# A change to a kernel

A Trainium2 kernel in Tile. Each change is traced through the code before it is run; then its result is given, and at the end why.

## The inputs

From the reference program:

~~~python
kernel_name = 'mk_xattn_seq_d1_seqx_r2_da25b8'
~~~

The reference program's inputs, by name, type and shape:

~~~text
x: float32 [4, 2048, 512]
ctx_1024: float32 [4, 77, 512]
mask_BxSxS2_bk1: bool [4, 2048, 77]
L0_xattn_wq: float32 [512, 512]
L0_xattn_wk: float32 [512, 512]
L0_xattn_wv: float32 [512, 512]
L0_xattn_wo: float32 [512, 512]
L0_xattn_gamma: float32 [512]
L0_xattn_beta: float32 [512]
~~~

## The kernel

This version passes the check below.

~~~python
import contextlib
from contextlib import ExitStack
import concourse.bass as bass
import concourse.tile as tile
from concourse import mybir
from concourse._compat import with_exitstack
F32 = mybir.dt.float32
F32R = mybir.dt.float32r
BF16 = mybir.dt.bfloat16
U8 = mybir.dt.uint8
AF = mybir.ActivationFunctionType
ALU = mybir.AluOpType
AX = mybir.AxisListType
PSUM = bass.MemoryType.PSUM
P = 128
D = 512
H = 16
HD = 32
NK = 77
TAIL_K = 19
NK2 = NK + TAIL_K
NP = H // 2
PW = 160
GH = 4
NG = H // GH
HEADS = [GH * g + j for j in range(GH) for g in range(NG)]
NC_D = D // P
BLK = 256
GRP = 2 * BLK
PLACES = []
for b in range(4):
    cuts = sorted({0, NK - TAIL_K, NK} | {k for k in range(NK) if (b * NK + k) % P == 0})
    for k0, k1 in zip(cuts, cuts[1:]):
        PLACES += [(b, k0, k1, a) for a in ((None,) if k0 < NK - TAIL_K else (0, 1))]
MASKED = -3.38e38
EPS = 1.0e-5
WARM = 9
SR = 64
NPB = 3
KSCALE = 1.0 / HD**0.5
LATE = 48
LAST = 56
ORDER = """
R1 R0 R3 E l0 l2 C2 C0 C1 C3 g5 M4.4 A0 M0.1 M12.4 A1 M1.3 A3 M8.4 K2 A2 H2 J3 p i3 g4 J1 K0 i2 S0 I2 j2 S1 T0.1
e0.1 T0.2 H0 T0.0 j3 e0.0 T1.0 T0.3 e0.2 T1.1 Q4 T1.2 e0.3 F0 T1.3 I0 e1.2 r0 n0 S2 q4 e1.0 S3 T2.3 T2.0 Q7 i5 T2.1
e1.3 F2 j5 T2.2 t0 e1.1 Q6 i4 F1 g7 r1 Y1 e2.0 F3 L1 n1 T3.2 Q5 x1 T3.1 e2.1 q6 T3.3 e3.3 j4 t1 B0 e3.2 T3.0 P0.4s
q7 x2 e2.3 q5 P0.7s S4 D0 P0.5s e3.0 S6 P0.10s T4.3 P0.0s G0 B2 e3.1 R2 T4.0 g6 P0.2s e4.3 r3 P0.8s G3 n3 P0.11s B1
e2.2 D2 P0.6s T4.1 T4.2 e4.1 G2 r2 Q8 i7 t3 x11 n2 P0.3s e4.2 P0.9s T6.0 P0.1s T6.2 e4.0 j7 x0 Q9 T6.3 Z13.s t2
e6.0 Z0.s G1 e6.3 S5 r4 P1.0s T6.1 n4 P1.7s q8 Q10 e6.2 T5.3 P1.6s T5.0 P1.10s e6.1 T5.2 P1.3s T5.1 P1.5s i6 S7 t4
P1.1s Z1.s e5.3 Q11 j6 P1.11s T7.2 P1.9s e7.2 T7.3 Z2.s q9 P1.8s r6 e7.3 D1 Q13 n6 P1.4s T7.0 P1.2s T7.1 e7.0 g9
q10 x3 e7.1 Z12.s V0 q13 g8 q11 Z11.s a0.0 r7 e5.0 t6 V1 Z10.s n7 Z7.s e5.1 b0.0 S9 N t7 a1.1 Q12 e5.2 b1.1 P3.9s
a1.0 P3.5s r5 T9.0 n5 P3.11s e9.0 Q14 b1.0 P3.3s T9.2 Z8.s e9.2 T9.1 P3.2s T9.3 P3.4s e9.3 t5 Y0 S8 P3.10s a0.1 O2
P3.7s q12 i9 T8.1 P3.0s T8.0 e9.1 P2.3s T8.3 P3.8s q14 Z9.s e8.0 O3 T8.2 P3.1s b0.1 P3.6s e8.3 +2 Z5.s r9 P2.0s n9
e8.2 S10 +3 P2.7s S11 P2.2s T10.0 e8.1 s2 P2.9s O1 j9 s3 T10.3 e10.3 r8 T10.1 v1 g10 Q15 +1 e10.1 Z4.s t9 n8 P2.6s
k2 x6 T10.2 P2.11s e10.0 V3 f2 t8 i8 T11.3 P4.11s O0 e11.3 T11.2 P2.4s j8 q15 P4.9s a3.0 T11.0 P2.8s k3 T11.1 P2.1s
a3.1 S12 w2 e10.2 M16.4 P2.5s b3.1 Q19 +0 P4.6s e11.1 r10 P4.5s T12.2 n10 P2.10s b3.0 e11.2 T12.0 P4.10s O6 s0
P4.7s i10 f3 P4.8s s1 P4.0s e11.0 q19 T12.3 S13 e12.2 t10 v0 w3 V2 P4.3s r11 x7 T13.2 a2.0 n11 e13.2 P4.1s T13.1 O7
Z6.s +6 P4.4s T12.1 a2.1 k1 b2.0 P4.2s b2.1 e12.0 Z3.s f1 t11 O4 x4 x5 e12.3 g11 s6 P5.5s e12.1 j10 T13.3 P5.0s O5
T13.0 x13 k0 P5.10s r12 +7 e13.3 f0 +4 s7 S14 e13.1 +5 V4 T14.1 e13.0 v3 w0 T14.0 P5.8s T14.3 S15 n12 a4.1 P5.6s s5
e14.0 P5.3s Q17 r13 s4 P5.1s k7 T14.2 x9 v2 P5.11s t12 e14.3 P5.2s n13 Q18 P5.9s i11 T15.2 w1 q17 k4 P5.7s b4.1 k5
j11 a4.0 Q16 q18 e14.2 t13 x8 f5 e14.1 b4.0 P6.4s O9 q16 P5.4s k6 T15.1 T15.3 f7 T15.0 e15.0 O8 +9 s9 e15.3 f4 w7
P6.6s e15.2 P6.7s S16 +8 r14 V5 T16.1 e16.1 n14 w4 T16.2 w5 T16.0 x10 e16.2 S17 s8 P6.10s P6.0s t14 Q21 v4 a5.1
P6.11s e15.1 P6.1s f6 b5.1 P6.5s T17.0 a5.0 P6.9s T16.3 Q20 e16.3 g12 r15 T17.2 P6.3s n15 b5.0 e16.0 P6.8s q21
P6.2s T17.3 O11 e17.0 x15 T17.1 x12 r16 M20.4 w6 k9 q20 t15 k8 f9 O10 i12 +11 e17.3 s11 n16 w9 e17.2 P7.10s S18 +10
P7.5s V6 T18.1 e18.1 P7.9s j12 T18.0 x14 T18.2 P7.2s a6.0 S19 s10 e18.2 P7.3s t16 P7.6s Q23 v5 e17.1 P7.8s P7.1s
T18.3 f8 P7.4s T19.0 a6.1 e18.3 P7.7s T19.3 Q22 P7.0s T19.2 e19.3 g13 r17 b6.1 n17 P7.11s b6.0 x17 k11 O13 q22
e18.0 T19.1 f11 t17 e19.2 O12 q23 P8.7s e19.0 r18 +13 w11 n18 w8 s13 k10 P8.2s i13 P8.11s S20 +12 P8.0s j13 V7
T20.1 g14 e20.1 T20.2 P8.3s T20.0 P8.9s e20.2 S21 s12 x16 P8.5s t18 Q25 v6 a7.1 P8.10s e19.1 P8.6s f10 b7.1 P8.4s
T20.3 a7.0 P8.1s T21.0 Q24 e21.0 P8.8s T21.2 x19 b7.0 e20.3 r19 T21.1 n19 T21.3 O15 e20.0 q25 M24.4 k13 r20 t19 k12
f13 O14 i14 +15 e21.3 s15 n20 q24 w13 e21.2 w10 S22 +14 P9.10s V8 T22.1 e22.1 P9.9s j14 T22.0 x18 T22.2 P9.5s a8.0
S23 s14 e22.2 P9.2s t20 P9.3s Q26 v7 P9.7s e21.1 P9.4s T22.3 f12 P9.6s T23.2 a8.1 e22.3 P9.1s b8.0 Q27 P9.8s b8.1
r21 P9.11s T23.3 n21 e23.3 P9.0s T23.0 g15 k15 O17 e22.0 t21 f15 e23.2 q26 P10.4s O16 T23.1 x21 e23.0 +17 P10.7s
q27 P10.5s s17 k14 P10.11s r22 P10.3s i15 S24 +16 n22 P10.10s V9 T24.1 e24.1 g16 T24.2 w15 T24.0 P10.6s j15 e24.2
S25 s16 P10.1s P10.9s t22 Q29 a9.1 P10.2s e23.1 v8 w12 T24.3 P10.8s T25.0 a9.0 f14 P10.0s e24.3 T25.3 Q28 x23 b9.1
r23 e24.0 b9.0 q29 n23 T25.1 e25.0 O19 T25.2 x20 k17 M28.4 k16 f17 r24 t23 i16 O18 e25.3 +19 P11.2s s19 n24 w17
e25.2 q28 w14 S26 +18 P11.10s V10 T26.1 P11.4s j16 T26.0 P11.8s a10.0 T26.2 P11.6s e26.1 S27 s18 x22 P11.7s t24 Q30
v9 e26.2 P11.5s P11.11s f16 T26.3 e25.1 g17 b10.0 P11.9s T27.2 Q31 P11.1s a10.1 T27.0 e26.3 P11.3s r25 T27.3 n25
P11.0s q30 e27.3 x25 b10.1 O21 T27.1 k19 t25 e26.0 f19 q31 P12.7s e27.2 O20 r26 w16 +21 P12.1s s21 e27.0 n26 w19 L2
P12.5s k18 S28 +20 P12.9s i17 V11 T28.1 g18 e28.1 T28.2 P12.10s j17 T28.0 P12.11s S29 s20 e28.2 P12.0s P12.6s t26
Q33 v10 P12.4s a11.1 e27.1 P12.2s f18 b11.1 P12.3s T29.0 a11.0 T28.3 Q32 e28.3 P12.8s r27 T29.2 x24 n27 b11.0 e28.0
T29.1 q33 O23 k20 T29.3 e29.0 M32.4 q32 r28 t27 k21 O22 i18 f21 +23 P13.10s e29.3 s23 x27 w18 e29.2 S30 +22 n28 w21
P13.5s V12 T30.1 e30.1 P13.9s T30.0 P13.6s T30.2 j18 a12.0 S31 x26 s22 e30.2 P13.2s T30.3 Q34 P13.3s t28 e29.1
P13.1s v11 P13.4s a12.1 T31.0 P13.7s f20 e30.3 T31.3 Q35 P13.11s T31.2 g19 e31.3 r29 P13.8s b12.1 P13.0s b12.0 n29
k23 q34 O25 T31.1 e30.0 f23 t29 e31.2 O24 +25 e31.0 P14.4s s25 x29 w20 k22 r30 q35 n30 P14.2s i19 S32 g20 +24
P14.7s V13 T32.1 e32.1 P14.10s j19 T32.2 P14.9s T32.0 e32.2 w23 S33 s24 P14.11s t30 Q37 P14.3s a13.1 v12 e31.1 x28
P14.5s T32.3 f22 b13.1 a13.0 P14.6s e32.3 T33.0 Q36 P14.1s r31 T33.2 P14.8s e32.0 q37 n31 P14.0s b13.0 x31 T33.1
e33.0 O27 T33.3 M36.4 k25 t31 k24 f25 e33.3 O26 q36 P15.1s r32 P15.6s +27 i20 w22 s27 n32 w25 e33.2 P15.10s S34 +26
e33.1 V14 x30 T34.1 j20 P15.11s T34.0 a14.0 P15.2s T34.2 e34.1 S35 P15.4s s26 P15.8s t32 Q38 v13 e34.2 P15.5s g21
f24 T34.3 a14.1 P15.0s e34.3 T35.3 P15.9s b14.0 Q39 P15.7s b14.1 e35.3 P15.3s T35.2 r33 T35.0 n33 k27 q38 e34.0 O29
T35.1 e35.2 f27 t33 e35.0 O28 q39 P16.4s r34 x33 +29 n34 k26 g22 s29 P16.11s i21 P16.7s S36 +28 w27 j21 V15 T36.1
P16.5s e36.1 T36.2 w24 T36.0 P16.1s e36.2 S37 s28 P16.6s f26 P16.10s t34 Q41 a15.1 e35.1 P16.8s T36.3 P16.0s v14
T37.1 a15.0 P16.9s e36.3 T37.0 P16.2s Q40 b15.1 x32 r35 e36.0 P16.3s b15.0 n35 T37.3 e37.0 O31 r36 q41 T37.2 k29
M40.4 k28 t35 f29 i22 O30 +31 P17.10s e37.3 s31 x35 n36 w26 q40 e37.2 w29 S38 +30 P17.5s V16 P17.9s T38.1 e38.1 j22
T38.0 x34 T38.2 P17.2s a16.0 S39 s30 e38.2 P17.3s t36 P17.6s Q42 v15 P17.8s e37.1 P17.1s f28 T38.3 P17.7s T39.0
a16.1 e38.3 P17.4s T39.3 Q43 P17.0s T39.2 g23 e39.3 r37 b16.1 n37 P17.11s b16.0 T39.1 k31 O33 q42 e38.0 f31 t37
e39.2 q43 P18.4s O32 r38 x37 +33 e39.0 n38 g24 s33 P18.7s k30 P18.6s i23 S40 P18.5s +32 P18.2s j23 V17 T40.1 e40.1
P18.1s T40.2 P18.11s T40.0 e40.2 w28 S41 s32 P18.10s t38 Q45 v16 a17.1 P18.8s e39.1 w31 f30 b17.1 P18.9s T41.0
a17.0 P18.3s T40.3 Q44 e40.3 r39 T41.2 x39 n39 b17.0 e40.0 P18.0s T41.1 q45 x36 O35 e41.0 T41.3 w30 M44.4 r40 k33
t39 k32 f33 O34 i24 +35 s35 e41.3 q44 n40 w33 e41.2 P19.10s S42 +34 P19.5s V18 T42.1 e42.1 P19.9s j24 T42.0 x38
T42.2 P19.2s a18.0 S43 s34 e42.2 P19.3s t40 P19.6s Q46 v17 e41.1 P19.8s P19.1s T42.3 f32 P19.4s T43.0 a18.1 e42.3
P19.7s T43.3 Q47 P19.0s T43.2 e43.3 g25 r41 b18.1 n41 P19.11s b18.0 x41 q46 k35 O37 T43.1 e42.0 f35 t41 e43.2 q47
P20.7s O36 r42 w32 +37 e43.0 n42 P20.1s s37 L3 k34 w35 i25 P20.5s S44 +36 P20.9s j25 V19 T44.1 e44.1 P20.10s T44.2
P20.11s T44.0 P20.4s e44.2 S45 s36 P20.6s t42 g26 Q49 v18 a19.1 P20.8s e43.1 P20.2s f34 b19.1 P20.3s T45.0 a19.0
x43 T44.3 Q48 e44.3 P20.0s r43 T45.2 x40 n43 b19.0 e44.0 w34 T45.1 q49 O39 e45.0 T45.3 M48.4 t43 k37 k36 f37 O38
r44 e45.3 +39 s39 e45.2 q48 n44 w37 P21.10s S46 i26 +38 P21.5s V20 T46.1 e46.1 P21.4s j26 T46.0 P21.9s T46.2 a20.0
x42 S47 s38 e46.2 P21.2s t44 P21.6s Q50 v19 e45.1 P21.3s P21.8s T46.3 f36 P21.1s T47.0 a20.1 e46.3 P21.7s T47.3 Q51
P21.0s T47.2 k39 g27 r45 b20.1 n45 P21.11s e47.3 b20.0 x45 q50 O41 T47.1 e46.0 f39 t45 e47.2 q51 P22.7s O40 r46
P22.6s +41 e47.0 n46 P22.11s s41 P22.9s k38 P22.1s i27 S48 +40 w36 P22.4s j27 V21 T48.1 e48.1 P22.2s T48.2 P22.5s
T48.0 e48.2 g28 S49 s40 w39 t46 Q53 P22.3s v20 a21.1 e47.1 P22.8s f38 P22.10s b21.1 T49.0 P22.0s a21.0 T48.3 x47
Q52 e48.3 r47 T49.2 n47 b21.0 x44 e48.0 T49.1 w38 q53 O43 e49.0 T49.3 M52.4 r48 k41 t47 i28 f41 O42 +43 k40 s43
e49.3 q52 n48 w41 e49.2 P23.10s S50 +42 P23.5s V22 T50.1 e50.1 P23.9s j28 T50.0 x46 s42 P23.2s a22.0 S51 T50.2
P23.3s e50.2 t48 P23.6s Q54 v21 P23.8s a22.1 P23.1s e49.1 T50.3 f40 P23.4s T51.3 P23.7s T51.2 e50.3 Q55 P23.0s
b22.0 r49 g29 T51.1 e51.3 n49 P23.11s b22.1 x49 q54 k43 O45 e50.0 f43 t49 e51.2 P24.10s r50 T51.0 O44 P24.7s q55
e51.0 n50 w40 +45 P24.1s s45 i29 P24.3s S52 P24.11s +44 k42 j29 P24.9s V23 e51.1 T52.1 P24.8s T52.2 x58 T52.0 a23.0
P24.5s f42 S53 e52.0 t50 x56 P24.0s Q58 e52.1 T52.3 g31 r51 P24.2s T53.3 n51 e52.2 x62 T53.1 x60 Q57 q58 P24.6s
e53.1 b23.0 P24.4s t51 w43 e52.3 T53.2 S54 P25.4s a23.1 T53.0 P25.1s Q59 T54.2 P25.9s e54.2 T54.1 g30 b23.1 e53.0
r52 T54.3 P25.0s n52 Q56 T54.0 w42 e54.3 s44 x55 P25.10s q57 v22 e53.2 P25.2s t52 P25.8s S55 P25.3g e53.3 P25.7s
M56.4 V24 T55.3 e54.0 T55.2 M60.4 P25.6s O47 r53 T55.0 a24.0 n53 i31 q56 P25.11s b24.0 P25.5s e54.1 q59 x59 T55.1
j31 S56 i30 t53 X49 a24.1 k44 r54 P26.0s O46 T56.2 P26.10g e55.3 P26.11s b24.1 n54 +47 x51 T56.3 e55.2 P26.9s T56.0
P26.3s O49 P26.4g +46 x48 e55.1 j30 t54 P26.1s e55.0 s47 S57 f44 s49 e56.0 V25 T56.1 r55 s46 a25.0 e56.3 T57.0 O48
n55 w44 T57.2 P26.5s e57.2 y49 P26.2s P26.7g t55 a25.1 x50 Q61 P26.6g e56.2 P26.8g b25.0 v23 P27.4s e56.1 T57.1
P27.0s T57.3 u49 P27.6s b25.1 S58 e57.3 P27.1g +48 P27.3g Q62 T58.3 P27.8g e57.0 T58.1 P27.10g P27.2g r56 T58.2
e57.1 n56 T58.0 s48 V26 k47 r57 q62 e58.2 P27.11g t56 u48 S59 e58.0 n57 Q60 T59.3 T59.2 e58.3 T59.1 z49 a26.1 y48
a26.0 X51 w49 k45 z48 P27.5s Q63 e58.1 t57 f45 e59.2 q60 P28.0s r58 P27.7s T59.0 O51 e59.1 P28.2g P27.9s b26.0 n58
q61 P28.1s b26.1 e59.3 x54 q63 w48 S60 s51 k46 P28.7g P28.6g T60.1 e59.0 O50 P28.3g T60.3 P28.10g T60.2 e60.3
P28.4g x52 T60.0 u51 P28.11s t58 e60.1 S61 P28.5s P28.9s V27 r59 T61.1 e60.2 w45 n59 T61.2 y51 a27.0 O52 a27.1 +50
e60.0 t59 e61.2 T61.3 P29.8s P29.4g X55 P29.1g +52 x53 f47 e61.3 T61.0 P28.8s S62 r60 P29.10s b27.1 X54 e61.1 T62.3
T62.2 O53 n60 w47 T62.0 e61.0 P29.11s b27.0 T62.1 P29.6s e62.1 r61 P29.2s s50 n61 O55 P29.9s t60 e62.3 x57 P29.5a
+53 P29.0g t61 e62.0 P29.7g S63 f46 V28 s53 a28.0 T63.0 T63.1 P30.0s a28.1 O54 u50 s55 P30.9a P30.8s P29.3g P30.4a
P30.11s y50 P30.5g e62.2 P30.10s T63.3 u53 P30.6s b28.0 X57 P30.3g b28.1 P30.7a P30.2s O56 r62 e63.3 y55 P30.1s n62
s52 e63.0 T63.2 s54 u52 O57 e63.1 +56 t62 e63.2 y53 V29 z50 h63.0 z53 a29.0 m63.0 h63.1 s56 V30 a29.1 U62.9s U62.4a
b29.0 w53 U62.5g U62.3a y52 U62.1s X59 a30.0 b29.1 m63.1 w50 U62.10a s57 U62.8s O58 a30.1 U62.6s b30.0 u57 U62.0a
t63 U62.7s u55 x63 u54 U62.2s b30.1 U63.1a O60 U63.0s U63.7g y57 U62.11a x61 z52 +58 w52 z51 U63.11s s58 O59 w46
U63.4s +60 u58 y54 U63.8g y58 u56 s60 X62 U63.3g z54 W62 s59 u60 w54 U63.2s c62 U63.6g O61 y60 U63.5a U63.10g y56
U63.9a u59 y59 d62 z59 O62 z60 z57 z58 +61 z56 W63 s62 w56 c63 w51 X63 s61 u62 w57 d63 O63 u61 w58 y62 z55 y61 w55
z62 z61 s63 w61 w59 u63 y63 w62 z63 w60 w63
"""
SLOTS = {
    "mm": (
        "5012367450123457602315476023715420136754323016547341561502347165342176524731065234275631027345014326"
        "0157432065105417026354701352761043526710576340215734610532746015237426031752463107412506347152063572"
        "0416352076342157063412573216054372601537614205371642605134726013540627351046723542701635420175460327"
        "1456302750341267504137524603157264037465102374516370524617302546521074365207147213051263743615702543"
        "7621530647214063736074251672406735261062345062450732450762"
    ),
    "q": "1010101010101010",
    "xth": "10101010101010101",
    "xtl": "10101010101010101",
    "xtf": "010101010101010101010101010101",
    "PT": "1010101010101010101010101010101010",
    "B": "0101011010101010101010101010101010",
    "AH": "1010010101010101010101010101010101",
    "AL": "1010010101010101010101010101010101",
    "o": "765401237654314526014536702145637021546307215463072145637025321",
    "nm": "0120102101201201201201201201201201201201201201201201201201201201",
    "sum": "0120102101201201201201201201201201201201201201201201201201201201",
    "ri": "0120120120120120120120120120120120120120120120120120120120120120",
    "st": "0120120120120120120120120120120120120120120120120120120120120120",
    "mv": "012012012012012012012012",
    "rn": "012010210210210210210210",
    "mb": "0101",
    "m8": "0000",
}
@with_exitstack
def xattn_layernorm(
    ctx: ExitStack,
    tc: tile.TileContext,
    x: bass.AP,
    xT: bass.AP,
    xT0: bass.AP,
    ctxT: bass.AP,
    mask: bass.AP,
    wq: bass.AP,
    wk: bass.AP,
    wv: bass.AP,
    wo: bass.AP,
    gamma: bass.AP,
    beta: bass.AP,
    out: bass.AP,
):
    nc = tc.nc
    NB = mask.shape[0]
    TPB = mask.shape[2]
    NT = NB * TPB
    NBLK = NT // 2
    ctx.enter_context(tc.manual_schedule())
    const = ctx.enter_context(tc.tile_pool(name="const", bufs=1))
    sb = ctx.enter_context(tc.tile_pool(name="sb", bufs=1))
    tiny = ctx.enter_context(tc.tile_pool(name="tiny", bufs=1))
    ps = ctx.enter_context(tc.tile_pool(name="ps", bufs=1, space=PSUM))
    slots = {tag: iter(places) for tag, places in SLOTS.items()}
    def buf(shape, dtype, tag, name):
        pool = tiny if shape[-1] <= H else sb
        return pool.tile(shape, dtype, tag=tag + next(slots[tag]), name=name)
    def once(held, key, shape, dtype, tag):
        if key not in held:
            held[key] = buf(shape, dtype, tag, f"{tag}_{key}")
        return held[key]
    def bank(name):
        return ps.tile([P, 512], F32, tag="mm" + next(slots["mm"]), name=name)
    const.tile([P, 96], F32, name="pad")
    wqh = const.tile([P, NC_D, D], F32R, name="wqh")
    wql = const.tile([P, NC_D, D], F32R, name="wql")
    woh = const.tile([P, NC_D, D], F32R, name="woh")
    wol = const.tile([P, NC_D, D], F32R, name="wol")
    kct = const.tile([P, NG, NB, NK2], F32, name="kct")
    vsb = const.tile([NK2, NB, 2, D // 2], F32, name="vsb")
    gam = const.tile([P, D], F32, name="gam")
    bet = const.tile([P, D], F32, name="bet")
    small = const.tile([P, 128], F32, name="small")
    ident = const.tile([P, D // 2], F32, name="ident")
    warm = ident.bitcast(BF16)
    ident = ident[:, :P]
    mhalf, mneg, gates, eps = small[:, 0:2], small[:, 2:4], small[:, 4:5], small[:, 6:8]
    pbuf = [const.tile([P, NP, PW], F32, name=f"pbuf{i}") for i in range(NPB)]
    stage_a = buf([P, 2, NC_D, D], F32, "PT", name="stage_a")
    stage_b = buf([P, 2, NC_D, D], F32, "PT", name="stage_b")
    ctx_f = buf([P, NC_D, NB * NK2], F32, "B", name="ctx_f")
    ctx_h = buf([P, NC_D, NB * NK2], F32R, "B", name="ctx_h")
    wvh = [buf([P, D], F32R, "o", name=f"wvh{c}") for c in range(NC_D)]
    wv2 = [buf([P, 2, D], F32R, t, name=f"wvl{t}") for t in ("AH", "AL")]
    wvl = [wv2[c // 2][:, c % 2] for c in range(NC_D)]
    ctx_2 = [buf([P, 2, NB * NK2], F32R, t, name=f"ctx_l{t}") for t in ("AH", "AL")]
    ctx_s = [[ctx_h[:, c, : NB * NK], ctx_2[c // 2][:, c % 2, : NB * NK]] for c in range(NC_D)]
    def wview(w, c):
        return w[c * P : (c + 1) * P, :]
    def split(hi, lo, src):
        nc.scalar.copy(hi, src)
        nc.vector.tensor_tensor(lo, src, hi.bitcast(F32), ALU.subtract)
    def keys_of(h):
        return slice(TAIL_K, NK2) if h % 2 == 0 else slice(0, NK)
    fx, xh, xl, qd, qp, pts, m8s, mbs = {}, {}, {}, {}, {}, {}, {}, {}
    scs, nmax, sums, bts, ahs, als, pas = {}, {}, {}, {}, {}, {}, {}
    od, pos, mvs, rns, vd, ris, parts = {}, {}, {}, {}, {}, {}, {}
    ends, tmps = {}, {}
    pe_words = [w for w in ORDER.split() if w[0] in "HBQSVWXO"]
    def load_xT(g, c):
        fx[g, c] = buf([P, 2, GRP], F32, "xtf", name=f"xtf_{g}_{c}")
        nc.sync.dma_start(fx[g, c], xT[g, :, c : c + 2])
    def cast_xT(g, c):
        nc.scalar.copy(once(xh, g, [P, NC_D, GRP], F32R, "xth")[:, c : c + 2], fx[g, c])
    def split_xT(g, c):
        l = once(xl, g, [P, NC_D, GRP], F32R, "xtl")
        nc.gpsimd.tensor_tensor(l[:, c : c + 2], fx.pop((g, c)), xh[g][:, c : c + 2].bitcast(F32), ALU.subtract)
    def q_rows(pq, m, g, rs):
        n = 0
        for c in range(NC_D):
            for w, r in ((wqh, xh), (wqh, xl), (wql, xh)):
                nc.tensor.matmul(pq, w[:, c, m * P : (m + 1) * P], r[g][:, c, rs], start=(n == 0), stop=(n == 11))
                n += 1
    def q_visit(g, m):
        pq = qp[g, m] = bank(f"pq_{g}_{m}")
        if g:
            q_rows(pq, m, g, slice(0, GRP))
        else:
            for i in range(2):
                q_rows(pq[:, i * BLK : (i + 1) * BLK], m + i, 0, slice(BLK, GRP))
    def q_evac(g, m):
        pq = qp.pop((g, m))
        if g:
            nc.vector.tensor_copy(once(qd, g, [P, NG, GRP], F32, "q")[:, m, :], pq)
        else:
            nc.vector.tensor_copy(qd[0][:, m : m + 2, BLK:], pq.rearrange("p (m r) -> p m r", m=2))
    def keys_part(pks, m, cs):
        for c in cs:
            n = 0
            for w, i in ((woh, 0), (woh, 1), (wol, 0)):
                nc.tensor.matmul(
                    pks[m][:, : NB * NK],
                    w[:, c, m * P : (m + 1) * P],
                    ctx_s[c][i],
                    start=(c == 0 and n == 0),
                    stop=(c == NC_D - 1 and n == 2),
                )
                n += 1
    def keys_evac(m, eng):
        pk = pks[m][:, : NB * NK].rearrange("p (b k) -> p b k", b=NB)
        for dst, src in ((kct[:, m, :, TAIL_K:], pk), (kct[:, m, :, :TAIL_K], pk[:, :, NK - TAIL_K :])):
            if eng is nc.scalar:
                eng.activation(dst, src, AF.Copy, scale=KSCALE)
            else:
                eng.tensor_scalar(dst, src, KSCALE, None, ALU.mult)
    def value_zeros():
        for a, z0 in ((0, 64), (1, 32), (1, 64)):
            nc.gpsimd.memset(vsb[z0 : z0 + 32, :, a], 0.0)
    def values(g):
        pv = vd[g] = bank(f"pv_{g}")
        rows = slice(g * P, min(g * P + P, NB * NK))
        n = 0
        for c in range(NC_D):
            for i, v in ((0, wvh), (0, wvl), (1, wvh)):
                nc.tensor.matmul(pv[: rows.stop - rows.start], ctx_s[c][i][:, rows], v[c], start=(n == 0), stop=(n == 11))
                n += 1
    def values_evac(g, eng):
        rows = min(P, NB * NK - g * P)
        vr = vd[g, 1] = buf([P, D], F32, "o", name=f"v_{g}")
        if eng is nc.scalar:
            eng.copy(vr[:rows], vd.pop(g)[:rows])
        else:
            eng.tensor_copy(vr[:rows], vd.pop(g)[:rows])
    def place(n, queue):
        b, k0, k1, cols = PLACES[n]
        g, r0 = divmod(b * NK + k0, P)
        src = vd[g, 1][r0 : r0 + k1 - k0].rearrange("p (a d) -> p a d", a=2)
        a = slice(0, 2) if cols is None else slice(cols, cols + 1)
        z0 = k0 + TAIL_K if cols == 1 else k0
        queue.dma_start(vsb[z0 : z0 + k1 - k0, b, a], src[:, a])
    def load_wv(c):
        nc.sync.dma_start(stage_b[:, 0, c], wview(wv, c))
    def cast_wv(c):
        nc.gpsimd.dma_start(wvh[c], wview(wv, c))
    def gate():
        nc.gpsimd.tensor_copy(gates, stage_a[:, 1, NC_D - 1, D - 1 :])
    def split_wv(c):
        nc.vector.tensor_tensor(wvl[c], stage_b[:, 0, c], wvh[c].bitcast(F32), ALU.subtract)
    def load_wo(c):
        nc.sync.dma_start(stage_b[:, 1, c], wview(wo, c))
    def cast_wo():
        nc.gpsimd.dma_start(woh, wo.rearrange("(c p) e -> p c e", p=P))
    def load_affine(i):
        nc.sync.dma_start((gam, bet)[i], (gamma, beta)[i].to_broadcast((P, D)))
    def split_wo(c):
        nc.vector.tensor_tensor(wol[:, c], stage_b[:, 1, c], woh[:, c].bitcast(F32), ALU.subtract)
    def idents():
        nc.gpsimd.memset(ident, 0.0)
        nc.gpsimd.affine_select(ident, ident, [[-1, P]], ALU.not_equal, 1.0, base=0, channel_multiplier=1)
    def load_mask(b):
        m8s[b] = buf([P, TPB, NK2], U8, "m8", f"m8_{b}")
        nc.sync.dma_start(m8s[b], mask[b])
    def mask_bias(t, n):
        b, t0 = divmod(t, TPB)
        ts = slice(t0, t0 + n)
        mb = once(mbs, b, [P, TPB, NK2], BF16, "mb")
        nc.vector.tensor_scalar(mb[:, ts], m8s[b][:, ts], MASKED, None, ALU.mult)
    def early_waits(mm, t):
        after = pe_words[pe_words.index(f"S{t}") + 1]
        for part in parts[int(after[1:])] if after[0] == "V" else ():
            info = mybir.DependencyInfo(mybir.DependencyClass.Sync, mybir.DependencyReason.DATA)
            tc.add_manual_dep(mm.ins, part.ins.name, info, reason="values' product waits ahead of the scores")
    def scores(t):
        qs, first = qd[t // 4], True
        rs = slice((t % 4) * P, (t % 4) * P + P)
        sc = scs[t] = [bank(f"sc_{t}_{j}") for j in range(GH)]
        for g in range(NG):
            for r0 in range(0, P, SR):
                for j in range(GH):
                    q = slice(HD * j, HD * (j + 1))
                    mm = nc.tensor.matmul(
                        sc[j][r0 : r0 + SR, g * NK : (g + 1) * NK],
                        qs[q, g, rs.start + r0 : rs.start + r0 + SR],
                        kct[q, g, t // TPB, keys_of(j)],
                        start=True,
                        stop=True,
                    )
                    if first:
                        early_waits(mm, t)
                    first = False
    def maxima(t, lo, hi):
        pb = pbuf[t % NPB]
        mb = mbs[t // TPB]
        nm = once(nmax, t, [P, H], F32, "nm")
        for h in HEADS[lo:hi]:
            g, j = divmod(h, GH)
            nc.vector.tensor_tensor_reduce(
                pb[:, h // 2, (h % 2) * NK : (h % 2 + 1) * NK],
                scs[t][j][:, g * NK : (g + 1) * NK],
                mb[:, t % TPB, keys_of(h)],
                -1.0,
                3.0e38,
                ALU.add,
                ALU.min,
                accum_out=nm[:, h : h + 1],
            )
    def exps(t, lo, hi):
        pb = pbuf[t % NPB]
        sm = once(sums, t, [P, H], F32, "sum")
        for h in HEADS[lo:hi]:
            nc.scalar.activation(
                pb[:, h // 2, (h % 2) * NK : (h % 2 + 1) * NK],
                pb[:, h // 2, (h % 2) * NK : (h % 2 + 1) * NK],
                AF.Exp,
                bias=nmax[t][:, h : h + 1],
                scale=-1.0,
                accum_out=sm[:, h : h + 1],
            )
    def recip(t):
        nc.vector.reciprocal(once(ris, t, [P, H], F32, "ri"), sums[t])
    def normalise(t):
        pv = pbuf[t % NPB][:, :, : 2 * NK].rearrange("p q (a k) -> p q a k", a=2)
        rv = ris[t].rearrange("p (q a) -> p q a", a=2)[:, :, :, None]
        nc.gpsimd.tensor_tensor(pv, pv, rv.to_broadcast((P, NP, 2, NK)), ALU.mult)
    def half_view(ap, r):
        return ap.rearrange("p (g r a) -> p g r a", r=2, a=2)[:, :, r]
    def recip_half(t, r):
        nc.vector.reciprocal(half_view(once(ris, t, [P, H], F32, "ri"), r), half_view(sums[t], r))
    def normalise_half(t, r):
        pv = pbuf[t % NPB].rearrange("p (g r) w -> p g r w", r=2)[:, :, r, : 2 * NK]
        pv = pv.rearrange("p g (a k) -> p g a k", a=2)
        rv = half_view(ris[t], r)[:, :, :, None]
        nc.gpsimd.tensor_tensor(pv, pv, rv.to_broadcast((P, NG, 2, NK)), ALU.mult)
    def transp(t):
        b, tt = divmod(t, 2)
        bt = once(bts, b, [P, 5, 2 * NP * 32], F32, "B")
        if b < NBLK - 1:
            bt = bt.rearrange("p c (q t r) -> p c q t r", q=NP, t=2)[:, :, :, tt, :]
        else:
            bt = bt.rearrange("p c (t q r) -> p c q t r", q=NP, t=2)[:, :, :, tt, :]
        nc.vector.transpose(
            bt.rearrange("p c q r -> p q c r"),
            pbuf[t % NPB].rearrange("p q (c r) -> p q c r", c=5),
        )
    def regroup_part(b, n, queue, cols=slice(0, 2 * NP * 32)):
        pt = once(pts, b, [P, 4, 2, 2 * NP * 32], F32, "PT")
        c, i = divmod(n, 4)
        bt = bts[b][32 * i : 32 * i + 32, :, cols]
        src = bt[:, 2:3].to_broadcast((32, 2, cols.stop - cols.start)) if c == 2 else bt[:, c : c + 4 : 3]
        parts.setdefault(b, []).append(queue.dma_start(pt[32 * c : 32 * c + 32, i, :, cols], src))
    def regroup_tile(t, n, queue):
        tt = t % 2
        regroup_part(t // 2, n, queue, slice(tt * NP * 32, (tt + 1) * NP * 32))
    def av(b):
        pt = pts[b].rearrange("p i a (q t r) -> p i a q t r", q=NP, t=2)
        for i in range(2):
            pas[b, i] = bank(f"pa_{b}_{i}")
        for g in range(NG):
            for j in range(GH):
                h = g * GH + j
                nc.tensor.matmul(
                    pas[b, g // 2][HD * j : HD * (j + 1), (g % 2) * BLK : (g % 2 + 1) * BLK],
                    vsb[:, 2 * b // TPB, h % 2, HD * (h // 2) : HD * (h // 2 + 1)],
                    pt[:NK2, :, h % 2, h // 2].rearrange("p i t r -> p t i r"),
                    start=True,
                    stop=True,
                )
    def av_tile(t):
        b, tt = divmod(t, 2)
        pt = pts[b].rearrange("p i a (t q r) -> p i a t q r", q=NP, t=2)
        pas[b, tt] = bank(f"pa_{b}_{tt}")
        for g in range(NG):
            for j in range(GH):
                h = g * GH + j
                nc.tensor.matmul(
                    pas[b, tt][HD * j : HD * (j + 1), g * P : (g + 1) * P],
                    vsb[:, t // TPB, h % 2, HD * (h // 2) : HD * (h // 2 + 1)],
                    pt[:NK2, :, h % 2, tt, h // 2],
                    start=True,
                    stop=True,
                )
    def at_part(a, b, i, by_tile):
        if by_tile:
            return a[:, :, i * P : (i + 1) * P], pas[b, i].rearrange("p (m r) -> p m r", m=NG)
        return a[:, 2 * i : 2 * i + 2], pas[b, i].rearrange("p (m r) -> p m r", m=2)
    def av_hi(b, i, by_tile=False):
        nc.scalar.copy(*at_part(once(ahs, b, [P, NG, BLK], F32R, "AH"), b, i, by_tile))
    def av_lo(b, i, by_tile=False):
        l, pv = at_part(once(als, b, [P, NG, BLK], F32R, "AL"), b, i, by_tile)
        nc.vector.tensor_tensor(l, pv, at_part(ahs[b], b, i, by_tile)[0].bitcast(F32), ALU.subtract)
    def load_x(t):
        if t < LAST:
            od[t] = buf([P, D], F32, "o", name=f"o_{t}")
        else:
            od[t] = once(ends, t // 4, [P, 4, D], F32, "xth" if t < LAST + 4 else "xtl")[:, t % 4]
        nc.sync.dma_start(od[t], x[t * P : (t + 1) * P, :])
    def resid(t):
        pos[t] = bank(f"po_{t}")
        nc.tensor.matmul(pos[t], ident, od[t], start=True, stop=False)
    def o_proj(t):
        b, tt = divmod(t, 2)
        rs = slice(tt * P, tt * P + P)
        ah, al = ahs[b], als[b]
        first = t not in pos
        if first:
            pos[t] = bank(f"po_{t}")
        for c in range(NC_D):
            for n, (a, w) in enumerate(((ah, woh), (ah, wol), (al, woh))):
                nc.tensor.matmul(
                    pos[t],
                    a[:, c, rs],
                    w[:, c, :],
                    start=(first and c == 0 and n == 0),
                    stop=(c == NC_D - 1 and n == 2),
                )
    def residual(t):
        nc.vector.tensor_tensor(od[t], pos.pop(t), od[t], ALU.add)
    def hold(t):
        nc.scalar.copy(once(tmps, t // 2, [P, 2, D], F32, "xtf")[:, t % 2], pos.pop(t))
    def residual_late(t):
        nc.gpsimd.tensor_tensor(od[t], tmps[t // 2][:, t % 2], od[t], ALU.add)
    def moments(t):
        b, tt = divmod(t, 2)
        st = buf([P, 6], F32, "st", name=f"st_{t}")
        nc.vector.bn_stats(st, od[t])
        nc.vector.bn_aggr(once(mvs, b, [P, 2, 2], F32, "mv")[:, tt, :], st)
    def rsqrt(b):
        rn = rns[b] = buf([P, 2, 2], F32, "rn", name=f"rn_{b}")
        mv = mvs[b]
        nc.gpsimd.tensor_tensor(rn[:, 0, :], mv[:, :, 1], eps, ALU.add)
        nc.gpsimd.tensor_tensor(rn[:, 0, :], rn[:, 0, :], mhalf, ALU.pow)
        nc.gpsimd.tensor_tensor(rn[:, 1, :], mv[:, :, 0], rn[:, 0, :], ALU.mult)
        nc.gpsimd.tensor_tensor(rn[:, 1, :], rn[:, 1, :], mneg, ALU.mult)
    def scale(t):
        o = od[t]
        tt = t % 2
        rn = rns[t // 2]
        nc.scalar.activation(o, o, AF.Identity, bias=rn[:, 1, tt : tt + 1], scale=rn[:, 0, tt : tt + 1])
    def affine(t):
        o = od[t]
        nc.gpsimd.tensor_tensor(o, o, gam, ALU.mult)
        nc.gpsimd.tensor_tensor(o, o, bet, ALU.add)
    def store(t):
        nc.sync.dma_start(out[t * P : (t + 1) * P, :], od.pop(t))
    def moments_one(t):
        st = buf([P, 6], F32, "st", name=f"st_{t}")
        nc.vector.bn_stats(st, pos.get(t, od[t]))
        mvs[t, 1] = tiny.tile([P, 4], F32, tag="mvt", bufs=64 - LATE, name=f"mvt_{t}")
        nc.vector.bn_aggr(mvs[t, 1][:, :2], st)
    def rsqrt_one(t):
        mv = mvs[t, 1]
        nc.gpsimd.tensor_tensor(mv[:, 2:3], mv[:, 1:2], eps[:, :1], ALU.add)
        nc.gpsimd.tensor_tensor(mv[:, 2:3], mv[:, 2:3], mhalf[:, :1], ALU.pow)
    def shift_one(t):
        mv = mvs[t, 1]
        nc.gpsimd.tensor_scalar(mv[:, 3:4], mv[:, 0:1], mv[:, 2:3], -1.0, ALU.mult, ALU.mult)
    def scale_one(t):
        mv = mvs[t, 1]
        nc.scalar.activation(od[t], pos.pop(t, od[t]), AF.Identity, bias=mv[:, 3:4], scale=mv[:, 2:3])
    def centre(t):
        nc.vector.scalar_tensor_tensor(od[t], pos.pop(t, od[t]), mvs[t, 1][:, 0:1], gam, ALU.subtract, ALU.mult)
    def finish(t):
        nc.vector.scalar_tensor_tensor(od[t], od[t], mvs[t, 1][:, 2:3], bet, ALU.mult, ALU.add)
    nc.vector.memset(warm, 0.0)
    nc.gpsimd.memset(mhalf, -0.5)
    nc.gpsimd.memset(mneg, -1.0)
    nc.gpsimd.memset(eps, EPS)
    for pb in pbuf:
        nc.gpsimd.memset(pb[:, :, 2 * NK :], 0.0)
    pw = bank("pw")
    for i in range(WARM):
        nc.tensor.matmul(pw, warm[:, :P], warm, start=True, stop=True)
    for c in range(0, NC_D, 2):
        fx[0, c] = buf([P, 2, GRP], F32, "xtf", name=f"xtf_0_{c}")
    xh[0] = buf([P, NC_D, GRP], F32R, "xth", name="xth_0")
    xl[0] = buf([P, NC_D, GRP], F32R, "xtl", name="xtl_0")
    qd[0] = buf([P, NG, GRP], F32, "q", name="q_0")
    x0h, x0l = xh[0][:, :, :BLK], xl[0][:, :, :BLK]
    f0 = {c: fx[0, c].rearrange("p c r -> p (c r)").rearrange("p (h c r) -> p h c r", h=2, c=2) for c in (0, 2)}
    for c in range(0, NC_D, 2):
        nc.sync.dma_start(f0[c][:, 0], xT0[0, :, c : c + 2])
        nc.sync.dma_start(stage_a[:, 0, c], wview(wq, c))
        nc.sync.dma_start(stage_a[:, 0, c + 1], wview(wq, c + 1))
    for c in range(0, NC_D, 2):
        nc.sync.dma_start(ctx_f[:, c : c + 2, : NB * NK], ctxT[:, c : c + 2])
    for c in range(NC_D):
        nc.sync.dma_start(stage_a[:, 1, c], wview(wk, c))
    load_mask(0)
    for c in range(0, NC_D, 2):
        nc.sync.dma_start(f0[c][:, 1], xT0[1, :, c : c + 2])
    value_zeros()
    pq0 = [bank(f"pq_0_{m}") for m in range(NG)]
    for c in range(NC_D):
        split(x0h[:, c], x0l[:, c], f0[c // 2 * 2][:, 0, c % 2])
        split(wqh[:, c], wql[:, c], stage_a[:, 0, c])
        for m in range(NG):
            for n, (w, r) in enumerate(((wqh, x0h), (wqh, x0l), (wql, x0h))):
                nc.tensor.matmul(
                    pq0[m][:, :BLK],
                    w[:, c, m * P : (m + 1) * P],
                    r[:, c, :],
                    start=(c == 0 and n == 0),
                    stop=(c == NC_D - 1 and n == 2),
                )
    for c in range(NC_D):
        split(ctx_s[c][0], ctx_s[c][1], ctx_f[:, c, : NB * NK])
        split(woh[:, c], wol[:, c], stage_a[:, 1, c])
    for m in range(0, NG, 2):
        nc.scalar.copy(qd[0][:, m, :BLK], pq0[m][:, :BLK])
        nc.vector.tensor_copy(qd[0][:, m + 1, :BLK], pq0[m + 1][:, :BLK])
    pks = [bank(f"pk_{m}") for m in range(NG)]
    for c in range(NC_D):
        for m in range(NG):
            keys_part(pks, m, (c,))
    for c in range(0, NC_D, 2):
        split(xh[0][:, c : c + 2, BLK:], xl[0][:, c : c + 2, BLK:], f0[c][:, 1])
    for c in range(0, NC_D, 2):
        fx[1, c] = stage_a[:, 0, c : c + 2]
    q4, by = H // 4, {"s": nc.sync, "a": nc.scalar, "g": nc.gpsimd}
    ops = {
        "H": lambda k, part: q_visit(0, k), "I": lambda k, part: q_evac(0, k),
        "K": lambda k, part: keys_evac(k, nc.scalar), "J": lambda k, part: keys_evac(k, nc.vector),
        "E": lambda k, part: gate(), "A": lambda k, part: load_wv(k), "C": lambda k, part: cast_wv(k),
        "F": lambda k, part: split_wv(k), "B": lambda k, part: values(k), "D": lambda k, part: values_evac(k, nc.vector),
        "o": lambda k, part: values_evac(k, nc.scalar),
        "R": lambda k, part: load_wo(k), "p": lambda k, part: cast_wo(), "G": lambda k, part: split_wo(k),
        "Y": lambda k, part: load_affine(k), "N": lambda k, part: idents(),
        "L": lambda k, part: load_mask(k), "M": mask_bias,
        "l": lambda k, part: nc.sync.dma_start(fx[1, k], xT[1, :, k : k + 2]),
        "g": lambda k, part: load_xT(k // 2, k % 2 * 2),
        "i": lambda k, part: cast_xT(k // 2, k % 2 * 2), "j": lambda k, part: split_xT(k // 2, k % 2 * 2),
        "Q": lambda k, part: q_visit(*divmod(k, 4)), "q": lambda k, part: q_evac(*divmod(k, 4)),
        "S": lambda k, part: scores(k), "T": lambda k, part: maxima(k, q4 * part, q4 * part + q4),
        "e": lambda k, part: exps(k, q4 * part, q4 * part + q4), "r": lambda k, part: recip(k),
        "n": lambda k, part: normalise(k), "h": recip_half, "m": normalise_half, "t": lambda k, part: transp(k),
        "V": lambda k, part: av(k), "W": lambda k, part: av_tile(k), "a": av_hi, "b": av_lo,
        "c": lambda k, part: av_hi(k // 2, k % 2, True), "d": lambda k, part: av_lo(k // 2, k % 2, True),
        "x": lambda k, part: load_x(k), "X": lambda k, part: resid(k), "O": lambda k, part: o_proj(k),
        "+": lambda k, part: residual(k), "s": lambda k, part: (moments_one if k >= LATE else moments)(k),
        "v": lambda k, part: rsqrt(k), "k": lambda k, part: scale(k), "f": lambda k, part: affine(k),
        "u": lambda k, part: rsqrt_one(k), "y": lambda k, part: centre(k), "z": lambda k, part: finish(k),
        "w": lambda k, part: store(k), "*": lambda k, part: hold(k), "#": lambda k, part: residual_late(k),
        "@": lambda k, part: (rsqrt_one(k), shift_one(k)), "%": lambda k, part: scale_one(k),
    }
    for word in ORDER.split():
        op, (k, part) = word[0], (word[1:] + ".").split(".")[:2]
        if op in "PU":
            (regroup_part if op == "P" else regroup_tile)(int(k), int(part[:-1]), by[part[-1]])
        elif op == "Z":
            place(int(k), by[part])
        else:
            ops[op](int(k or 0), int(part or 0))
def kernel(
    x,
    ctx_1024,
    mask_BxSxS2_bk1,
    L0_xattn_wq,
    L0_xattn_wk,
    L0_xattn_wv,
    L0_xattn_wo,
    L0_xattn_gamma,
    L0_xattn_beta,
):
    import numpy as np
    import concourse.bacc as bacc
    from concourse.bass_utils import run_bass_kernel_spmd
    x = np.asarray(x)
    c = np.asarray(ctx_1024)
    mk = np.asarray(mask_BxSxS2_bk1)
    B, S, Dm = x.shape
    NKc = c.shape[1]
    N = B * S
    xf = np.ascontiguousarray(x.reshape(N, Dm))
    arrays = {
        "x": xf,
        "xT": np.ascontiguousarray(xf.reshape(N // GRP, GRP, Dm // P, P).transpose(0, 3, 2, 1)),
        "xT0": np.ascontiguousarray(xf[:GRP].reshape(2, BLK, Dm // P, P).transpose(0, 3, 2, 1)),
        "ctxT": np.ascontiguousarray(c.reshape(B * NK, Dm // P, P).transpose(2, 1, 0)),
        "mask": np.ascontiguousarray(
            np.concatenate([mk[..., NK - TAIL_K :], mk], 2).reshape(B, S // P, P, NK2).transpose(0, 2, 1, 3)
        ),
        "wq": np.ascontiguousarray(L0_xattn_wq),
        "wk": np.ascontiguousarray(L0_xattn_wk),
        "wv": np.ascontiguousarray(np.asarray(L0_xattn_wv).reshape(Dm, NP, 2, HD).transpose(0, 2, 1, 3).reshape(Dm, Dm)),
        "wo": np.ascontiguousarray(L0_xattn_wo),
        "gamma": np.ascontiguousarray(L0_xattn_gamma).reshape(1, Dm),
        "beta": np.ascontiguousarray(L0_xattn_beta).reshape(1, Dm),
    }
    nc = bacc.Bacc("TRN2", target_bir_lowering=False, num_devices=1, dynamic_dma_scratch_size=8192)
    args = [
        nc.dram_tensor(n, a.shape, mybir.dt.from_np(a.dtype), kind="ExternalInput").ap() for n, a in arrays.items()
    ]
    o = nc.dram_tensor("out", (N, Dm), F32, kind="ExternalOutput").ap()
    with tile.TileContext(nc, schedule_with_timeline_sim=True) as tc:
        xattn_layernorm(tc, *args, o)
    r = run_bass_kernel_spmd(nc, [arrays], core_ids=[0])
    return r.results[0]["out"].reshape(B, S, Dm)
~~~

## The check

Each version is built for the chip and then run in the instruction-level simulator with its race detector on. The run must end, and the outputs must be finite and agree with the reference within bounds. A version can fail by a data race, a semaphore race, a deadlock, NaN or inf, wrong values, a read of memory that it has not written, or a refusal by the build. The simulator fills memory that was never written with NaN and refuses most reads of bytes that still belong to an earlier tile. Tile gives a tile its slot at its first write; tiles of one tag take their slots in the order in which the code first writes them, while other ready work may be reordered; a deadlock over slots is found when the kernel is built.

## Change 1, to the kernel above

~~~diff
--- before.py
+++ after.py
@@ -36,6 +36,7 @@
 EPS = 1.0e-5
 WARM = 9
 SR = 64
+CT = 64
 NPB = 3
 KSCALE = 1.0 / HD**0.5
 LATE = 48
@@ -242,11 +243,14 @@
     def split_xT(g, c):
         l = once(xl, g, [P, NC_D, GRP], F32R, "xtl")
         nc.gpsimd.tensor_tensor(l[:, c : c + 2], fx.pop((g, c)), xh[g][:, c : c + 2].bitcast(F32), ALU.subtract)
+    def halves(out, w, r, first, last):
+        for i in range(0, P, CT):
+            nc.tensor.matmul(out, w[i : i + CT], r[i : i + CT], start=first and i == 0, stop=last and i == P - CT)
     def q_rows(pq, m, g, rs):
         n = 0
         for c in range(NC_D):
             for w, r in ((wqh, xh), (wqh, xl), (wql, xh)):
-                nc.tensor.matmul(pq, w[:, c, m * P : (m + 1) * P], r[g][:, c, rs], start=(n == 0), stop=(n == 11))
+                halves(pq, w[:, c, m * P : (m + 1) * P], r[g][:, c, rs], n == 0, n == 11)
                 n += 1
     def q_visit(g, m):
         pq = qp[g, m] = bank(f"pq_{g}_{m}")
@@ -473,13 +477,7 @@
             pos[t] = bank(f"po_{t}")
         for c in range(NC_D):
             for n, (a, w) in enumerate(((ah, woh), (ah, wol), (al, woh))):
-                nc.tensor.matmul(
-                    pos[t],
-                    a[:, c, rs],
-                    w[:, c, :],
-                    start=(first and c == 0 and n == 0),
-                    stop=(c == NC_D - 1 and n == 2),
-                )
+                halves(pos[t], a[:, c, rs], w[:, c, :], first and c == 0 and n == 0, c == NC_D - 1 and n == 2)
     def residual(t):
         nc.vector.tensor_tensor(od[t], pos.pop(t), od[t], ALU.add)
     def hold(t):
~~~

### Trace

1. The diff, hunk by hunk.
- Hunk 1 adds `CT = 64`.
- Hunk 2 adds `halves(out, w, r, first, last)`, which issues two matmuls into the same `out`, on partitions 0:64 and 64:128 of `w` and `r`.
- Hunk 3 makes `q_rows` call `halves`. It touches the `pq` banks (tag `mm`), `wqh`, `wql`, `xh` and `xl`.
- Hunk 4 makes `o_proj` call `halves`. It touches `pos[t]` (tag `mm`), `ahs`, `als`, `woh` and `wol`.
- No tile, tag, `SLOTS` string or `ORDER` word changes, so no space sum is needed.

2. `halves` by hand. `range(0, P, CT)` gives i = 0 and 64.
- i = 0: `w[0:64]`, `r[0:64]`, `start=first`. `stop` is false, because `i == P - CT` is 0 == 64.
- i = 64: `w[64:128]`, `r[64:128]`, `start` false, `stop=last`.
- Partitions are the contraction axis, so the two products add up to the old K = 128 product, provided both land in `out` one after the other.

3. Flags in `q_rows`, for `Q4` (g = 1, m = 0). `pq` is a whole bank, [128, 512] fp32, 2048 bytes per partition.
- n = 0 (c = 0, `wqh`, `xh`): matmul 0 has start, matmul 1 has neither flag.
- n = 5 (c = 1, `wql`, `xh`): matmuls 10 and 11 have neither flag.
- n = 11 (c = 3, `wql`, `xh`): matmul 22 has neither flag, matmul 23 has stop.
- That is 24 matmuls with one start and one stop. Matmul 0 writes all 128 output partitions and all 512 columns, so it sets every written-bit that the other 23 add onto. Taken in sequence, the group is well formed.

4. Does `H0`/`H2` lose a partial sum? `q_visit(0, k)` runs `q_rows(pq[:, i * BLK : (i + 1) * BLK], m + i, 0, ...)` for i = 0 and 1 in one bank. The second start clears the bits of the whole bank. All 24 matmuls of columns 0:256 come before it in the code, and a start clears bits, not data. Columns 0:256 therefore keep their finished sum for `q_evac`.

5. Flags in `o_proj`.
- `O2`: `first = t not in pos` is true. c = 0, n = 0, i = 0 starts, and c = 3, n = 2, i = 64 stops.
- `O49`: `X49` comes earlier and runs `nc.tensor.matmul(pos[t], ident, od[t], start=True, stop=False)`, so `first` is false. All 24 matmuls add onto bits which that matmul set over the whole bank.
- `O63` follows `X63` in the same way. `O48` has no `X` word and starts its own group.
- The flags are right in both forms.

6. Are the operands legal? `w[i : i + CT]` and `r[i : i + CT]` both start at partition 0 or both at 64. The Trainium skill, "TensorE: Matmul & The Clock Gate", states that the tile position must match the operands' start partitions, at 0/32/64/96, with the row taken from where `lhsT` and `rhs` start in SBUF. Both operands agree, and the output starts at PSUM partition 0. The two instructions are thus row tiles (0, 0) and (64, 0), each of 64 rows by 128 columns. The moving size is 512 or 256, within one bank. On float32r operands with 64 rows, the Trainium skill does not say, so no refusal is forecast from that.

7. Who writes the bytes read? The two halves together cover exactly the old operands. `split(wqh[:, c], wql[:, c], ...)`, `cast_xT`, `split_xT`, `cast_wo`, `split_wo`, `av_hi` and `av_lo` each write all 128 partitions, and they stand at the same places in the order. Both partition ranges have a writer under the same tile name, and Tile's read-after-write tracking adds the cross-engine waits.

8. Neighbours on TensorE. Each call of `halves` puts row tile 0 and row tile 64 back to back, with the same `out`. The next call begins with row tile 0 again, directly behind row tile 64. In `Q4` the sequence is 0, 64, 0, 64 and so on for 24 matmuls. Every one writes partitions 0:128, all four quadrants, and bytes 0 to 2047 of one bank. That gives 23 neighbouring pairs from different row tiles.

9. Is queue order enough for those pairs? The tensor engine page cited in step 6 has matmuls start and end in program order, but matmuls in distinct row groups run at the same time, their starts about 4 ns apart. A matmul of 512 columns streams for over 200 ns. The two writes therefore overlap for almost their whole length.

The Trainium skill, "PSUM — Partial Sum Buffer", states that different row tiles cannot access one PSUM bank at the same time and that software must synchronise them. It also reports that two TensorE writes from different row tiles of one tiling mode into one bank and quadrant raise the collision error at four or more fp32 columns. Here there are 256 or 512 columns.

10. Does any line close it? Tile gives two TensorE instructions on one bank queue order only, which does not suffice across row tiles.
- `halves` adds no wait and no `add_manual_dep`.
- `early_waits` only concerns the first matmul of `scores` and the regroup DMAs.
- The old single matmul spanned all 128 rows, so no second row tile existed in these groups. The hazard is created by the split.
- For contrast, `scores` uses row tiles `q = slice(HD * j, HD * (j + 1))` but writes `sc[j]` from `[bank(f"sc_{t}_{j}") for j in range(GH)]`, one bank per row tile. `halves` has no such separation.

The suspicion stands: two unsynchronised writes go to one bank.

11. Where is it first met? The opening `pq0` loop and `keys_part` keep their full-row matmuls. The first changed word in `ORDER` is `H2`, that is `q_visit(0, 2)`, writing `pq[:, 0:256]` of bank `pq_0_2`. Its first pair is `wqh[0:64, 0, 256:384]` with `xh[0][0:64, 0, 256:512]`, followed at once by the same slices on partitions 64:128. The pattern recurs in `H0`, in `Q4` to `Q63` and in `O0` to `O63`.

12. Remaining places. The count of `bank(...)` calls is unchanged, so `SLOTS["mm"]` is consumed as before and no new slot wait arises. `q_evac`, `residual` and `centre` read the bank after the last matmul through Tile's cross-engine dependency. The summation order changes only within fp32 rounding.

13. Weighing. Flags, shapes, writers and slots close. The one fault is the conflict of two row tiles on one PSUM bank and quadrant. It is present in every call of `halves` on every schedule, and it is first met at `H2`. Wrong values would only follow from that collision. A refusal by the build, on the bank rule or on the 64-row float32r form, is possible, but the printed lines do not show it. The forecast is a data race, a PSUM bank conflict between the two matmuls of `halves`.

Verdict before the run: it fails with a data race (chance of passing: 17 in 100).

### Result

The version failed with a data race.

~~~text
PsumBankConflict: PSUM bank conflict (core 0): PE WRITE(pq_0_2_304) and the earlier PE WRITE(pq_0_2_304) both use PSUM bank 1, partitions 0-31, and nothing orders them: the earlier instruction is PE instruction #115 and engine PE is only synchronized with PE instructions through #63. PSUM collision: two Tensor Engine matmuls from different row tiles (stationary operands at SBUF partitions 0 and 64, tiling mode 64x128) write the same PSUM bank quadrant (partitions 0-127 and 0-127) without ordering. The PE array runs different row tiles of one tiling mode concurrently; on trn2 this is NRT error 1004 (PSUM_COLLISION) at 4 or more fp32 columns per matmul and silently wrong sums at 1-2 columns.
Prior Instruction I-305 :  PE Matmult wait:S[Activation_49]>=19 out=[dt.float32@pq_0_2_304_set:[[512, 128], [1, 256]]] in=[dt.float32r@xth_0_114_set+256:[[2048, 64], [1, 256]], dt.float32r@wqh_70_set+256:[[2048, 64], [1, 128]]] start_tensor_calc=True stop_tensor_calc=False tile_size=(64, 128) tile_position=(0, 0) 
Current Instruction I-306 :  PE Matmult out=[dt.float32@pq_0_2_304_set:[[512, 128], [1, 256]]] in=[dt.float32r@xth_0_114_set+131328:[[2048, 64], [1, 256]], dt.float32r@wqh_70_set+131328:[[2048, 64], [1, 128]]] start_tensor_calc=False stop_tensor_calc=False tile_size=(64, 128) tile_position=(64, 0) 
~~~

## Trying a fix

Steps 8 to 11 already found this fault: `PsumBankConflict` names I-305 and I-306, writing `pq_0_2_304` in bank 1 from tile positions (0, 0) and (64, 0), with PE synchronized only through #63. A repair must supply a completion wait at every change of row tile within one bank.

~~~diff
--- before.py
+++ after.py
@@ -244,13 +244,26 @@
         l = once(xl, g, [P, NC_D, GRP], F32R, "xtl")
         nc.gpsimd.tensor_tensor(l[:, c : c + 2], fx.pop((g, c)), xh[g][:, c : c + 2].bitcast(F32), ALU.subtract)
-    def halves(out, w, r, first, last):
+    def halves(out, pairs, first, prev=None):
         for i in range(0, P, CT):
-            nc.tensor.matmul(out, w[i : i + CT], r[i : i + CT], start=first and i == 0, stop=last and i == P - CT)
-    def q_rows(pq, m, g, rs):
-        n = 0
-        for c in range(NC_D):
-            for w, r in ((wqh, xh), (wqh, xl), (wql, xh)):
-                halves(pq, w[:, c, m * P : (m + 1) * P], r[g][:, c, rs], n == 0, n == 11)
-                n += 1
+            for n, (w, r) in enumerate(pairs):
+                mm = nc.tensor.matmul(
+                    out,
+                    w[i : i + CT],
+                    r[i : i + CT],
+                    start=(first and i == 0 and n == 0),
+                    stop=(i == P - CT and n == len(pairs) - 1),
+                )
+                if n == 0 and prev is not None:
+                    info = mybir.DependencyInfo(mybir.DependencyClass.Sync, mybir.DependencyReason.DATA)
+                    tc.add_manual_dep(mm.ins, prev.ins.name, info, reason="row tiles share a PSUM bank")
+                prev = mm
+        return prev
+    def q_rows(pq, m, g, rs, prev=None):
+        pairs = [
+            (w[:, c, m * P : (m + 1) * P], r[g][:, c, rs])
+            for c in range(NC_D)
+            for w, r in ((wqh, xh), (wqh, xl), (wql, xh))
+        ]
+        return halves(pq, pairs, True, prev)
     def q_visit(g, m):
         pq = qp[g, m] = bank(f"pq_{g}_{m}")
@@ -258,6 +271,7 @@
             q_rows(pq, m, g, slice(0, GRP))
         else:
+            prev = None
             for i in range(2):
-                q_rows(pq[:, i * BLK : (i + 1) * BLK], m + i, 0, slice(BLK, GRP))
+                prev = q_rows(pq[:, i * BLK : (i + 1) * BLK], m + i, 0, slice(BLK, GRP), prev)
     def q_evac(g, m):
         pq = qp.pop((g, m))
@@ -476,7 +490,6 @@
         if first:
             pos[t] = bank(f"po_{t}")
-        for c in range(NC_D):
-            for n, (a, w) in enumerate(((ah, woh), (ah, wol), (al, woh))):
-                halves(pos[t], a[:, c, rs], w[:, c, :], first and c == 0 and n == 0, c == NC_D - 1 and n == 2)
+        pairs = [(a[:, c, rs], w[:, c, :]) for c in range(NC_D) for a, w in ((ah, woh), (ah, wol), (al, woh))]
+        halves(pos[t], pairs, first)
     def residual(t):
         nc.vector.tensor_tensor(od[t], pos.pop(t), od[t], ALU.add)
~~~

Each group now runs its 12 products on row tile 0, then 12 on row tile 64, with a Sync dependency at the change; `H0` and `H2` have a third wait between column blocks. Start and stop stay single per group, and no bank is added. The waits look back on PE's own queue, so they cannot deadlock. The main risk is that Tile drops a manual wait between two TensorE instructions, or keeps only its own queue-order edge, leaving the same conflict. Chance of passing: 66 in 100.

The patched version failed with a data race.

~~~text
PsumBankConflict: PSUM bank conflict (core 0): PE WRITE(pq_0_2_304) and the earlier PE WRITE(pq_0_2_304) both use PSUM bank 1, partitions 0-31, and nothing orders them: the earlier instruction is PE instruction #126 and engine PE is only synchronized with PE instructions through #66. PSUM collision: two Tensor Engine matmuls from different row tiles (stationary operands at SBUF partitions 0 and 64, tiling mode 64x128) write the same PSUM bank quadrant (partitions 0-127 and 0-127) without ordering. The PE array runs different row tiles of one tiling mode concurrently; on trn2 this is NRT error 1004 (PSUM_COLLISION) at 4 or more fp32 columns per matmul and silently wrong sums at 1-2 columns. Order the two with a semaphore wait, or put them on different banks. (neuron-cc's scheduler fences such pairs, in a pass concourse does not run; Tile serializes the accesses to each PSUM bank.)
[cut]
~~~

### A second try, on top of the first

The run shows that the first cause was right and its patch fell short. The later PE instruction is not shown, as the message is cut after its text. The earlier write moved from #115 to #126, 11 matmuls on, which is the last of the 12 on row tile 0 in `H2`; so the reordering took effect. PE is still synchronized only through #66, so the direct `add_manual_dep` from one matmul to the other gave no semaphore wait; likely Tile leaves that pair to queue order. The cure has to cross engines, as the edges in `early_waits` do. A small VectorE instruction must wait for the last matmul of the earlier row tile, and the first matmul of the next must wait for it. All three kinds of hand-over pass through `halves`: in `Q`/`O` groups, in `H0`/`H2`, and between their column blocks.

~~~diff
--- before.py
+++ after.py
@@ -246,4 +246,8 @@
     def halves(out, pairs, first, prev=None):
         for i in range(0, P, CT):
+            if prev is not None:
+                fence = nc.vector.memset(small[:, 8:9], 0.0)
+                info = mybir.DependencyInfo(mybir.DependencyClass.Sync, mybir.DependencyReason.DATA)
+                tc.add_manual_dep(fence.ins, prev.ins.name, info, reason="row tiles share a PSUM bank")
             for n, (w, r) in enumerate(pairs):
                 mm = nc.tensor.matmul(
@@ -255,6 +259,5 @@
                 )
                 if n == 0 and prev is not None:
-                    info = mybir.DependencyInfo(mybir.DependencyClass.Sync, mybir.DependencyReason.DATA)
-                    tc.add_manual_dep(mm.ins, prev.ins.name, info, reason="row tiles share a PSUM bank")
+                    tc.add_manual_dep(mm.ins, fence.ins.name, info, reason="row tiles share a PSUM bank")
                 prev = mm
         return prev
~~~

The `memset` waits for the earlier row tile's last matmul, and matmuls end in order, so a wait on the `memset` covers all 12. Both edges cross engines and follow code order, so no cycle arises. Column 8 of `small` is otherwise unused, so no space is added. What remains is whether the manual edge from a matmul to VectorE gives a wait, and whether the full-row `X` matmul ahead of row tile 0 is accepted. Chance of passing: 76 in 100.

The patched version passed the check.

The pass bears out that a wait through VectorE orders the row tiles; the patched version was not run on a chip. The patch cures the fault and keeps the 64-row split, but gives up the overlap of the two row tiles, and TensorE also waits behind earlier VectorE work. "A repair must supply a completion wait" and "The cure has to cross engines" are too strong: the message also allows different banks. The wait between column blocks was not tested alone.

## Why change 1 failed

The rule is the one that step 9 cites: different row tiles may not access one bank together, and software must synchronise them. By the message, a trn2 chip would report error 1004 for these writes (not run). Before the change each term was one 128-row matmul, so these groups had a single row tile and queue order protected the bank.

The trace in hindsight. Steps 9 and 10 decided it: two row tiles write one bank concurrently, and `halves` adds no wait. Step 11 named the exact pair, `wqh[0:64, 0, 256:384]` with `xh[0][0:64, 0, 256:512]` and the same slices on partitions 64:128, which matches the +256 and +131328 offsets.

Step 1 is false in its count: "Hunk 4 makes `o_proj` call `halves`". The diff has three hunks, since `halves` and the `q_rows` edit share the second.

The result settles the doubts of steps 6 and 13. The build accepted float32r operands at `tile_size=(64, 128)` and did not refuse the shared bank, so the conflict surfaced in the simulator. The recurrences claimed for `H0`, `Q4` to `Q63` and `O0` to `O63` follow from the code, but both failing runs stopped at `pq_0_2`. The patched version passed with a fence in every such group.

To carry over. When a matmul's contraction is split into partition slices of one tiling mode (here 64x128), each slice becomes a row tile that can run concurrently with the others. Check that slices in flight together write different PSUM banks, or that a real completion wait stands between two row tiles that use one bank and quadrant.
